# A change to a kernel

A Trainium2 kernel in raw Bass. Each change is traced through the code before it is run; then its result is given, and at the end why.

## The inputs

From the reference program:

~~~python
kernel_name = 'mk_hybrid_d1_jaxref_r8_484a71'
~~~

The reference program's inputs, by name, type and shape:

~~~text
L0_attn_a_x: float32 [4, 256, 512]
L0_attn_a_w_attn: float32 [1536, 512]
L0_attn_a_w_proj: float32 [512, 512]
L0_attn_a_adapter_wte: float32 [10, 512]
L0_attn_a_gating: float32 [1]
L0_attn_b_in_proj_w: float32 [18560, 512]
L0_attn_b_conv_w: float32 [10240, 1, 4]
L0_attn_b_conv_b: float32 [10240]
L0_attn_b_dt_bias: float32 [128]
L0_attn_b_A_log: float32 [128]
L0_attn_b_D: float32 [128]
L0_attn_b_norm_w: float32 [8192]
L0_attn_b_out_w: float32 [512, 8192]
L0_ffn_weight: float32 [512, 512]
L0_ffn_bias: float32 [512]
L0_ffn_centroids: float32 [64, 512]
L0_ffn_assignments: int32 [512]
~~~

## The kernel

This version passes the check below. Parts that the changes do not touch are left out, as marked.

~~~python
from contextlib import ExitStack
import numpy as np
import concourse.bass as bass
from concourse import mybir
F32 = mybir.dt.float32
F32R = mybir.dt.float32r
BF16 = mybir.dt.bfloat16
I32 = mybir.dt.int32
ALU = mybir.AluOpType
ACT = mybir.ActivationFunctionType
AX = mybir.AxisListType
P = 128
B, T, C = 4, 256, 512
ROWS = B * T
NT = ROWS // P
KT = C // P
EPS = 1e-5
MASKED = -1e30
HEADS, HD = 32, 16
# ... lines 20 to 23 left out
NCL = 64
# ... lines 25 to 27 left out
PAIRS = MH // 2 // MG
NXT = MH * MP // P
GHEADS = MH // MG
BLK = 3 * P
# ... lines 32 to 36 left out
def layernorm_stats(nc, dve, x, t, stats, mv, s, base):
    dve.bn_stats(stats[:, t, :], x[:, t, :]).then_inc(s["stat"], 1)
    dve.wait_ge(s["stat"], 2 * (base + t) + 1)
    dve.bn_aggr(mv[:, t, :], stats[:, t, :]).then_inc(s["stat"], 1)
def layernorm_rstd(pool, t, mv, mhalf, s, base):
    pool.wait_ge(s["stat"], 2 * (base + t + 1))
    pool.tensor_scalar(mv[:, t, 1:2], mv[:, t, 1:2], EPS, None, ALU.add).then_inc(s["veps"], 1)
    pool.wait_ge(s["veps"], base + t + 1)
    pool.tensor_tensor(mv[:, t, 1:2], mv[:, t, 1:2], mhalf[:, 0:1], ALU.pow).then_inc(s["rstd"], 1)
    pool.wait_ge(s["rstd"], base + t + 1)
# ... lines 47 to 49 left out
def build_layernorm(nc, sh, ctx, tag, bank0, n=NT, into=None, banks=2, xn=None):
    ln = Shared()
    ln.n = n
    ln.stats = ctx.enter_context(nc.sbuf_tensor(tag + "_stats", [P, NT, 6], F32))
    ln.mv = ctx.enter_context(nc.sbuf_tensor(tag + "_mv", [P, NT, 2], F32))
    ln.xn = xn
    if xn is None:
        ln.xn = ctx.enter_context(nc.sbuf_tensor(tag + "_xn", [P, 2, C], F32))
    ln.hi, ln.lo = into or [ctx.enter_context(nc.sbuf_tensor(tag + name, [P, KT, n * P], F32R))
                            for name in ("_xnT_hi", "_xnT_lo")]
    ln.bank0 = bank0
    ln.s = {k: sh.sem(f"{tag}_{k}") for k in ("stat", "veps", "rstd", "shift", "xn", "turned", "hi", "lo")}
# ... lines 62 to 70 left out
    def turn_pe(pe, t):
        pe.wait_ge(ln.s["xn"], t + 1)
        at_least(pe, ln.s["lo"], t + 1 - banks)
        for k in range(KT):
            last = pe.transpose(sh.ps[:, ln.bank0 + t % banks, k * P:(k + 1) * P],
                                ln.xn[:, t % 2, k * P:(k + 1) * P], sh.ident[:, :])
        last.then_inc(ln.s["turned"], 1)
    def place(t):
        return slice((t % ln.n) * P, (t % ln.n + 1) * P)
    def psum(t):
        return sh.ps[:, ln.bank0 + t % banks, :].rearrange("p (k c) -> p k c", k=KT)
    def hi_act(act, t):
        act.wait_ge(ln.s["turned"], t + 1)
        act.copy(ln.hi[:, :, place(t)], psum(t)).then_inc(ln.s["hi"], 1)
    def lo_dve(dve, t):
        dve.wait_ge(ln.s["hi"], t + 1)
        dve.tensor_tensor(ln.lo[:, :, place(t)], psum(t), ln.hi[:, :, place(t)].bitcast(F32),
                          ALU.subtract).then_inc(ln.s["lo"], 1)
    ln.stats_dve, ln.rstd_pool, ln.normalize_act = stats_dve, rstd_pool, normalize_act
    ln.turn_pe, ln.hi_act, ln.lo_dve, ln.place = turn_pe, hi_act, lo_dve, place
    return ln
def three_pass(pe, out, lhs, rhs, tiles=KT, fresh=True):
    for k in range(tiles):
        (lh, ll), (rh, rl) = lhs(k), rhs(k)
        pe.matmul(out, lh, rh, start=(fresh and k == 0), stop=False)
        pe.matmul(out, lh, rl, start=False, stop=False)
        last = pe.matmul(out, ll, rh, start=False, stop=(k == tiles - 1))
    return last
def build_attention(nc, sh, ins):
    with ExitStack() as ctx:
        def sb(name, shape, dt=F32):
            return ctx.enter_context(nc.sbuf_tensor("att_" + name, shape, dt))
        sem = lambda name: sh.sem("att_" + name)
        ps, x = sh.ps, sh.x
# ... lines 105 to 117 left out
        def isb(name, shape, dt=F32):
            return inner.enter_context(nc.sbuf_tensor("att_" + name, shape, dt))
        with inner:
# ... lines 121 to 134 left out
            made, misc = sem("made"), sem("misc_in")
# ... lines 136 to 139 left out
            turned, turn_out = sem("turned"), sem("turn_out")
# ... lines 141 to 155 left out
            def _(sp):
                def load_x(t):
                    sp.dma_start(x[:, t, :], ins["x"][t * P:(t + 1) * P, :]).then_inc(sh.x_arrived[t], 16)
# ... lines 159 to 183 left out
            def _(pool):
# ... lines 185 to 193 left out
                pool.memset(sh.mhalf[:, :], -0.5).then_inc(made, 1)
                pool.memset(sh.ident[:, :], 0.0).then_inc(made, 1)
                pool.memset(sh.zeros[:, :], 0.0).then_inc(made, 1)
                pool.wait_ge(made, 3)
                pool.affine_select(out=sh.ident[:, :], in_=sh.ident[:, :], compare_op=ALU.not_equal, fill=1.0,
                                   base=0, pattern=[[-1, P]], channel_multiplier=1).then_inc(made, 1)
# ... lines 200 to 207 left out
                for t in range(NT):
# ... lines 209 to 212 left out
                    if t == 0:
                        lo_split(8)
                        lo_split(10)
                        pool.affine_select(out=sh.mask_qk[:, :], in_=sh.zeros[:, :], compare_op=ALU.is_ge,
                                           fill=MASKED, base=0, pattern=[[-1, P]], channel_multiplier=1)\
                            .then_inc(made, 1)
                        pool.wait_ge(made, 4)
                        pool.tensor_copy(sh.ident16[:, :], sh.ident[:, :]).then_inc(made, 1)
# ... lines 221 to 234 left out
            def _(act):
                act.dma_start(cos[:, :, :], ins["cos"]).then_inc(misc, 16)
                act.dma_start(sin[:, :, :], ins["sin"]).then_inc(misc, 16)
                act.dma_start(gate[:, :], ins["gating"].partition_broadcast(P)).then_inc(misc, 16)
                def split_hi(n):
                    c, k = chunks[n]
                    act.wait_ge(w_in[n % NRAW], 16 * (n // NRAW + 1))
                    act.copy(wq_hi[:, c, k, :], wq_raw[:, n % NRAW, :]).then_inc(w_hi_done, 1)
# ... lines 243 to 247 left out
                def turn_to(dst, t, which, half):
                    act.wait_ge(turned, 4 * t + 2 * which + half + 1)
# ... lines 250 to 258 left out
                act.dma_start(pre_raw[:, :, 0:NPRE], ins["prefix_T"]).then_inc(misc, 16)
# ... lines 260 to 364 left out
            def _(pe):
# ... lines 366 to 373 left out
                def project(t, c, first, end):
# ... lines 375 to 377 left out
                    if first == 0:
                        if t == 0:
                            wait_lo(pe, KT * (c + 1))
# ... lines 381 to 386 left out
                        if c == 0:
                            pe.wait_ge(ln.s["lo"], t + 1)
# ... lines 389 to 392 left out
                def turn(t, which, half):
# ... lines 394 to 399 left out
                    last.then_inc(turned, 1)
                def scores(u):
                    b, hg = units[u]
                    if u == 0:
                        pe.wait_ge(made, 6)
# ... lines 405 to 427 left out
                pe.wait_ge(made, 4)
# ... lines 429 to 469 left out
                for g in range(HG):
                    last = pe.transpose(ps[:, 0, g * NPRE:(g + 1) * NPRE], ak_rows[:, 4 * g:4 * g + 4, :],
                                        sh.ident[0:NPRE, 0:NPRE])
                last.then_inc(ad_turned, 1)
        probs = sb("probs", [P, 3, 4, BLK])
        yT = sb("yT", [P, 2, HG, T])
        w_raw = sb("wp_raw", [P, 2, C])
        w_hi, w_lo = sb("wp_hi", [P, KT, C], F32R), sb("wp_lo", [P, KT, C], F32R)
# ... lines 478 to 484 left out
        y_hi, y_lo = sb("y_hi", [P, 2, KT, P], F32R), sb("y_lo", [P, 2, KT, P], F32R)
        wp_in = [sem(f"wp_in{k}") for k in range(KT)]
# ... lines 487 to 521 left out
        def _(sp):
            for k in range(KT):
                at_least(sp, wp_lo, k - 1)
                sp.dma_start(w_raw[:, k % 2, :], ins["w_proj_T"][k * P:(k + 1) * P, :]).then_inc(wp_in[k], 16)
        @block.gpsimd
        def _(pool):
# ... lines 528 to 533 left out
            for i in range(NI):
                pool.wait_ge(exped, i + 1)
                for cols in (slice(0, P), slice(T, BLK)):
                    diag = probs[:, i % 3, :, cols]
                    last = pool.affine_select(out=diag, in_=diag, compare_op=ALU.is_ge, fill=0.0, base=0,
                                              pattern=[[0, 4], [1, P]], channel_multiplier=-1)
                last.then_inc(causal, 1)
                if i < KT:
                    split_w(i)
        @block.scalar
        def _(act):
            for i in range(n_steps):
                if i < NI:
                    act.wait_ge(scored2, i + 1)
                    at_least(act, pv, i - 2)
                    act.activation(probs[:, i % 3, :, :], ps[:, 0:4, 0:BLK], ACT.Exp).then_inc(exped, 1)
# ... lines 550 to 555 left out
        def _(dve):
            def bank(n):
                return ps[:, 6 + n % 2, :]
            def run(stage, t):
                n = first_use[(stage, t)]
                dve.wait_ge(aux, n + uses[stage])
                if stage == "m_turn":
                    cols = qT[:, :, t * P:(t + 1) * P]
                    dve.tensor_tensor(cols, cols, bank(n)[:, 0:P].unsqueeze(1).broadcast_to([P, HG, P]),
                                      ALU.add).then_inc(aux_free, 1)
                elif stage == "a_scores":
# ... lines 567 to 572 left out
                elif stage == "a_turn":
# ... lines 574 to 581 left out
                elif stage == "a_values":
# ... lines 583 to 586 left out
                elif stage == "y_turn":
                    half_of = [bank(n + half).rearrange("p (h c) -> p h c", c=SLOT) for half in range(2)]
                    hs = [slice(16 * half, 16 * half + 16) for half in range(2)]
# ... lines 590 to 600 left out
                elif stage == "y_turn2":
                    src = bank(n).rearrange("p (k c) -> p k c", k=KT)
# ... lines 603 to 606 left out
                elif stage == "project":
# ... lines 608 to 610 left out
            for i in range(n_steps):
# ... lines 612 to 615 left out
                if 0 <= j < NI:
                    dve.wait_ge(pv, j + 1)
                    dve.tensor_copy(yT[:, (j // HG) % 2, j % HG, :], ps[:, 4 + j % 2, 0:T]).then_inc(pv_out, 1)
# ... lines 619 to 621 left out
        def _(pe):
            def scores(i):
# ... lines 624 to 627 left out
                for s in range(4):
                    out, r = ps[:, s, :], slice(32 * s, 32 * s + 32)
                    pe.matmul(out[:, 0:T], kT[r, hg, b * T:b * T + P], qT[r, hg, b * T:(b + 1) * T],
                              start=True, stop=False, skip_group_check=True)
                    last = pe.matmul(out[:, T:BLK], kT[r, hg, b * T + P:(b + 1) * T], qT[r, hg, b * T + P:(b + 1) * T],
                              start=False, stop=True, skip_group_check=True)
                last.then_inc(scored2, 1)
            def values(i):
# ... lines 636 to 638 left out
                for s in range(4):
                    out, h = ps[32 * s:32 * s + 32, 4 + i % 2, 0:T], 4 * hg + s
                    pe.matmul(out, v[:, 2 * b, h, :], probs[:, i % 3, s, 0:T], start=True, stop=False)
                    last = pe.matmul(out[:, P:T], v[:, 2 * b + 1, h, :], probs[:, i % 3, s, T:BLK],
                                     start=False, stop=True)
                last.then_inc(pv, 1)
            def run(stage, t):
                n = first_use[(stage, t)]
                b, tb = t // 2, slice((t % 2) * P, (t % 2 + 1) * P)
                if stage == "a_turn":
                    pe.wait_ge(a_exp, t + 1)
                elif stage == "a_values":
                    pe.wait_ge(aux_free, first_use[("a_turn", t)] + 1)
                elif stage == "y_turn":
                    pe.wait_ge(pv_out, HG * (b + 1))
                elif stage == "y_turn2":
                    pe.wait_ge(y_ready, t + 1)
                elif stage == "project":
                    pe.wait_ge(wp_lo, KT)
                    pe.wait_ge(aux_free, first_use[("y_turn2", t)] + 1)
                for part in range(uses[stage]):
                    at_least(pe, aux_free, n + part - 1)
                    out = ps[:, 6 + (n + part) % 2, :]
                    if stage == "m_turn":
                        last = pe.transpose(out[:, 0:P], qmax[:, t, :], sh.ident[:, :])
                    elif stage == "a_scores":
# ... lines 665 to 667 left out
                    elif stage == "a_turn":
                        for g in range(PG):
                            last = pe.transpose(out[0:8 * NPRE, g * P:(g + 1) * P], ea[:, t % 2, 8 * g:8 * g + 8, :],
                                                sh.ident[:, :])
                    elif stage == "a_values":
# ... lines 673 to 675 left out
                    elif stage == "y_turn":
                        for g in range(4):
                            last = pe.transpose(out[:, g * P:(g + 1) * P], yT[:, b % 2, 4 * part + g, tb],
                                                sh.ident[:, :])
                    elif stage == "y_turn2":
                        for k in range(KT):
                            last = pe.transpose(out[:, k * P:(k + 1) * P], y[:, t % 2, 8 * k:8 * k + 8, :],
                                                sh.ident[:, :])
                    elif stage == "project":
                        last = three_pass(pe, out, lambda k: (y_hi[:, t % 2, k, :], y_lo[:, t % 2, k, :]),
# ... lines 686 to 698 left out
                    run(*job)
SOFT = 8
def ffn_parts(nc, sh, ctx, tag, m, ln, logit_banks, dense_banks):
    f = Shared()
# ... lines 703 to 709 stand in the diff
    LAST = 2 * SOFT + 2
    def half_of(h):
        return slice(4 * h, 4 * h + 4)
    def logits_of(h):
        return ps[:, logit_banks[h], 0:4 * NCL].rearrange("p (t c) -> p t c", c=NCL)
    def w_high(act, k):
        act.wait_ge(f.w_in, 16)
        act.copy(m.w_hi[:, k, :], m.w_raw[:, k, :]).then_inc(f.w_hi_done, 1)
    def w_low(engine, k):
# ... lines 719 to 729 stand in the diff
            before_dense()
        at_least(pe, dense_read, t - len(dense_banks) + 1)
        bank = ps[:, dense_banks[t % len(dense_banks)], :]
        pe.matmul(bank, sh.two_ones[:, :], sh.bias_parts[:, :], start=True, stop=False)
        three_pass(pe, bank, lambda k: (ln.hi[:, k, ln.place(t)], ln.lo[:, k, ln.place(t)]),
                   lambda k: (m.w_hi[:, k, :], m.w_lo[:, k, :]), fresh=False).then_inc(dense, 1)
    def turn_best(pe, h):
        pe.wait_ge(sm, SOFT * h + 6)
        pe.transpose(ps[0:NCL, ln.bank0, h * P:(h + 1) * P], m.best[:, h, :], sh.ident[:, :]).then_inc(best_T, 1)
    def spread_mask(pe):
        pe.wait_ge(sm, LAST)
        pe.matmul(ps[:, ln.bank0 + 1, :], m.chosen, sh.one_hot[:, :], start=True, stop=True).then_inc(mask_ps, 1)
    def exp_half(act, h):
        act.wait_ge(sm, SOFT * h + 2)
        act.activation(m.prob[:, half_of(h), :], m.prob[:, half_of(h), :], ACT.Exp, scale=1.0 / TEMPERATURE)\
           .then_inc(ex, 1)
    def wait_x(engine, t):
        engine.wait_ge(f.x_odd if t % 2 else f.x_even, t // 2 + 1)
    def add_part(engine, t):
        engine.wait_ge(dense_read, t + 1)
        engine.tensor_tensor(x[:, t, :], x[:, t, :], m.part[:, t % 4, :], ALU.add)\
# ... lines 751 to 757 stand in the diff
                          m.row[:, 0, rows].unsqueeze(2).broadcast_to([P, 4, NCL]), ALU.subtract).then_inc(sm, 1)
    def best_half(dve, h):
        rows, prob = half_of(h), m.prob[:, half_of(h), :]
        dve.wait_ge(ex, h + 1)
        dve.tensor_reduce(m.row[:, 1, rows], prob, AX.X, ALU.add).then_inc(sm, 1)
        dve.wait_ge(sm, SOFT * h + 3)
        dve.reciprocal(m.row[:, 2, rows], m.row[:, 1, rows]).then_inc(sm, 1)
        dve.wait_ge(sm, SOFT * h + 4)
        dve.tensor_tensor(prob, prob, m.row[:, 2, rows].unsqueeze(2).broadcast_to([P, 4, NCL]), ALU.mult)\
           .then_inc(sm, 1)
        dve.wait_ge(sm, SOFT * h + 5)
        dve.tensor_reduce(m.best[:, h, :], prob.rearrange("p t c -> p c t"), AX.X, ALU.max).then_inc(sm, 1)
        dve.tensor_reduce(m.row[:, 0, rows], prob, AX.X, ALU.max).then_inc(sm, 1)
        dve.wait_ge(sm, SOFT * h + 7)
        dve.tensor_scalar(m.row[:, 3, rows], m.row[:, 0, rows], THRESHOLD, None, ALU.is_gt).then_inc(sm, 1)
    def cluster_mask(dve):
        dve.wait_ge(best_T, 2)
        dve.tensor_reduce(m.best_c, ps[0:NCL, ln.bank0, 0:2 * P], AX.X, ALU.max).then_inc(sm, 1)
        dve.wait_ge(sm, LAST - 1)
        dve.tensor_scalar(m.chosen, sh.zeros[0:NCL, :], m.best_c[:, 0:1], THRESHOLD, ALU.add, ALU.is_gt)\
           .then_inc(sm, 1)
# ... lines 779 to 781 left out
    def take_dense(dve, t):
        dve.wait_ge(dense, t + 1)
        if t >= 4:
            wait_x(dve, t - 4)
        dve.scalar_tensor_tensor(out=m.part[:, t % 4, :], in0=ps[:, dense_banks[t % len(dense_banks)], :],
                                 scalar=m.row[:, 3, t:t + 1], in1=m.mask, op0=ALU.mult, op1=ALU.mult)\
           .then_inc(dense_read, 1)
    def rows_pool(pool):
# ... lines 790 to 814 stand in the diff
            ln.stats_dve(dve, t)
        for t in range(NT):
            if t + 3 < NT:
# ... lines 818 to 827 stand in the diff
        cluster_mask(dve)
        for t in range(NT):
            take_dense(dve, t)
            if t % 2:
                add_part(dve, t)
    def rows_act(act, between):
        ln.normalize_act(act, 0)
        for t in range(NT):
# ... lines 836 to 844 stand in the diff
    return f
def build_ffn(nc, sh, ins):
    with ExitStack() as ctx:
        def sb(name, shape, dt=F32):
            return ctx.enter_context(nc.sbuf_tensor("ffn1_" + name, shape, dt))
        sem = lambda name: sh.sem("ffn1_" + name)
        m = Shared()
        m.w_raw, m.w_hi, m.w_lo = sb("w_raw", [P, KT, C]), sb("w_hi", [P, KT, C], F32R), sb("w_lo", [P, KT, C], F32R)
        m.prob, m.row, m.best = sb("prob", [P, NT, NCL]), sb("row", [P, 4, NT]), sb("best", [P, 2, NCL])
        m.best_c, m.chosen = sb("best_c", [NCL, 1])[:, :], sb("chosen", [NCL, P], BF16)[:, :]
# ... lines 855 to 861 stand in the diff
        bias_in, bias_done = sem("bias_in"), sem("bias_done")
        ln = build_layernorm(nc, sh, ctx, "ffn1_ln", 6)
        f = ffn_parts(nc, sh, ctx, "ffn1", m, ln, (2, 1), (3, 4, 5, 0, 2))
# ... lines 865 to 876 stand in the diff
            pool.wait_ge(bias_done, 1)
            pool.tensor_copy(sh.two_ones[:, :], two_ones[:, :]).then_inc(bias_done, 1)
            for t in range(4):
                ln.rstd_pool(pool, t)
            pool.wait_ge(c_done, 1)
            pool.tensor_tensor(sh.c_lo[:, :, :], c_raw[:, :, :], sh.c_hi[:, :, :].bitcast(F32), ALU.subtract)\
# ... lines 883 to 890 left out
            pool.affine_select(out=bias[:, :], in_=bias_high[:, :].bitcast(F32), compare_op=ALU.is_ge, fill=0.0,
                               base=0, pattern=[[0, C]], channel_multiplier=-1).then_inc(bias_done, 1)
            ln.rstd_pool(pool, 5)
            pool.affine_select(out=bias_low[:, :], in_=bias_low[:, :], compare_op=ALU.is_ge, fill=0.0,
                               base=-1, pattern=[[0, C]], channel_multiplier=1).then_inc(bias_done, 1)
            pool.wait_ge(bias_done, 6)
            pool.tensor_tensor(sh.bias_parts[:, :], bias[:, :], bias_low[:, :], ALU.add).then_inc(bias_done, 1)
            ln.rstd_pool(pool, 6)
            f.w_low(pool, 0)
            ln.rstd_pool(pool, 7)
# ... lines 901 to 907 stand in the diff
                .then_inc(hot, 1)
            f.rows_pool(pool)
        @block.scalar
        def _(act):
            def between(t):
                if t == 0:
                    act.wait_ge(c_in, 16)
                    act.copy(sh.c_hi[:, :, :], c_raw[:, :, :]).then_inc(c_done, 1)
                if 2 <= t < 2 + KT:
                    f.w_high(act, t - 2)
            f.rows_act(act, between)
# ... lines 919 to 922 left out
        def _(pe):
            def before_mask():
                pe.wait_ge(hot, 2)
            def before_logits():
                pe.wait_ge(c_done, 2)
            def before_dense():
                pe.wait_ge(bias_done, 7)
            f.rows_pe(pe, (), before_logits, before_dense, before_mask)
# ... lines 931 to 949 left out
def build_mixer(nc, sh, ins, out):
    with ExitStack() as ctx:
        def sb(name, shape, dt=F32):
            return ctx.enter_context(nc.sbuf_tensor("mix_" + name, shape, dt))
        sem = lambda name: sh.sem("mix_" + name)
        ps, x = sh.ps, sh.x
        w_stream, wo_stream = ins["w_in_stream"], ins["w_out_T"]
        cum_rows = nc.dram_tensor("cum_rows", (MH, ROWS), F32, kind="Internal").ap()
        xnT_hi = sb("xnT_hi", [P, KT, ROWS], F32R)
        xnT_lo = sb("xnT_lo", [P, KT, ROWS], F32R)
# ... lines 960 to 964 left out
        w_raw = sb("w_raw", [P, RAW, KT * P])
        w_split = sb("w_split", [P, 2, 2, KT, P], F32R)
# ... lines 967 to 978 left out
        with ExitStack() as inner:
            def isb(name, shape, dt=F32):
                return inner.enter_context(nc.sbuf_tensor("mdt_" + name, shape, dt))
            ln = build_layernorm(nc, sh, inner, "mln", 6, into=(xnT_hi, xnT_lo))
            wd_raw, wd_hi, wd_lo = isb("dt_raw", [P, KT, P]), isb("dt_hi", [P, KT, P], F32R), isb("dt_lo", [P, KT, P], F32R)
            head = isb("head", [MH, 3])
            z, e, s1, w2, pl = (isb(n, [MH, ROWS]) for n in ("z", "e", "s1", "w2", "poly"))
            dt, da, cum, ones = (isb(n, [MH, ROWS]) for n in ("dt", "da", "cum", "ones"))
            made, w_in, c_in, w_done = sem("dt_made"), sem("dt_w_in"), sem("dt_c_in"), sem("dt_w_done")
            proj, step, ex, moved = sem("dt_proj"), sem("dt_step"), sem("dt_exp"), sem("dt_moved")
            turned = sem("dt_turned")
# ... lines 990 to 992 left out
            def _(sp):
                sp.dma_start(wd_raw[:, :, :].rearrange("p k c -> p (k c)"), w_stream[0, :, :]).then_inc(w_in, 16)
                sp.dma_start(head[:, 0:1], ins["dt_bias"].unsqueeze(1)).then_inc(c_in, 16)
                sp.dma_start(head[:, 1:2], ins["A_log"].unsqueeze(1)).then_inc(c_in, 16)
                sp.dma_start(consts[:, :, :], ins["consts"]).then_inc(c_in, 16)
                sp.dma_start(lead_w[:, :], ins["lead_w"]).then_inc(c_in, 16)
                sp.dma_start(norm_w[:, :, :], ins["norm_w"]).then_inc(c_in, 16)
                for n in range(1, RAW + 1):
                    sp.dma_start(w_raw[:, n % RAW, :], w_stream[n, :, :]).then_inc(w_arrived[n % RAW], 16)
                sp.wait_ge(c_in, 5 * 16)
# ... lines 1003 to 1006 left out
            def _(pool):
# ... lines 1008 to 1014 left out
                pool.memset(ones[:, :], 1.0).then_inc(made, 1)
# ... lines 1016 to 1018 left out
            def _(act):
                ln.normalize_act(act, 0)
                for t in range(NT):
# ... lines 1022 to 1024 left out
                    if t == 1:
                        act.wait_ge(w_in, 16)
                        act.copy(wd_hi[:, :, :], wd_raw[:, :, :]).then_inc(w_done, 1)
                act.wait_ge(c_in, 5 * 16)
                act.activation(head[:, 2:3], head[:, 1:2], ACT.Exp).then_inc(ex, 1)
                for half in range(2):
                    cols = slice(half * 512, (half + 1) * 512)
                    act.wait_ge(proj, half + 1)
                    act.activation(e[:, cols], ps[:, half, :], ACT.Abs, bias=head[:, 0:1]).then_inc(ex, 1)
                    act.activation(z[:, cols], ps[:, half, :], ACT.Relu, bias=head[:, 0:1]).then_inc(ex, 1)
                act.wait_ge(ex, 5)
                act.activation(e[:, :], e[:, :], ACT.Exp, scale=-1.0).then_inc(ex, 1)
            @block.vector
            def _(dve):
# ... lines 1039 to 1049 left out
                dve.wait_ge(ex, 6)
# ... lines 1051 to 1063 left out
                dve.wait_ge(made, 1)
                for b in range(B):
                    tb = slice(b * T, (b + 1) * T)
                    chained(dve.tensor_tensor_scan(cum[:, tb], ones[:, tb], da[:, tb], 0.0, ALU.mult, ALU.add))
                for n in range(4):
                    dve.wait_ge(turned, n + 1)
# ... lines 1070 to 1073 left out
            def _(pe):
                for t in range(NT):
                    ln.turn_pe(pe, t)
                pe.wait_ge(w_done, 2)
                for half in range(2):
                    pe.wait_ge(ln.s["lo"], 4 * half + 4)
                    cols = slice(half * 512, (half + 1) * 512)
                    three_pass(pe, ps[:, half, :], lambda k: (wd_hi[:, k, :], wd_lo[:, k, :]),
                               lambda k: (xnT_hi[:, k, cols], xnT_lo[:, k, cols])).then_inc(proj, 1)
                pe.wait_ge(ex, 5)
                for n in (1, 2):
                    pe.wait_ge(w_lo_done, n)
                    for half in range(2):
                        cols = slice(half * 512, (half + 1) * 512)
                        three_pass(pe, ps[:, 2 * n - 2 + half, :],
                                   lambda k: (w_hi[:, n % 2, k, :], w_lo[:, n % 2, k, :]),
                                   lambda k: (xnT_hi[:, k, cols], xnT_lo[:, k, cols])).then_inc(projected, 1)
                for n in range(4):
                    pe.wait_ge(step, STEPS)
                    src = (dt, cum)[n // 2]
                    for j in range(4):
                        t = 4 * (n % 2) + j
                        last = pe.transpose(ps[:, 4 + n, j * P:(j + 1) * P], src[:, t * P:(t + 1) * P],
                                            sh.ident[:, :])
                    last.then_inc(turned, 1)
# ... lines 1099 to 1103 left out
        bcT = sb("bcT", [P, 2, ROWS])
        bT, cT = bcT[:, 0, :], bcT[:, 1, :]
        spread = sb("spread", [P, 2, B, BLK])
        cb = sb("cb", [P, B, BLK])
        decay = sb("decay", [P, 2, B, BLK])
        xT = sb("xT", [P, 2, ROWS])
        x_dt = sb("x_dt", [P, NT, P])
        gated = sb("gated", [P, 2, ROWS])
        g_hi, g_lo = sb("g_hi", [P, 4, ROWS], F32R), sb("g_lo", [P, 4, ROWS], F32R)
        square = sb("square", [P, ROWS])
        squares = sb("squares", [P, ROWS])
# ... lines 1115 to 1120 left out
        spread_in = [sem(f"spread_in{a}") for a in range(2)]
# ... lines 1122 to 1131 left out
        m = Shared()
        m.w_raw = flat(bcT[:, :, :], "a t").rearrange("p (k c) -> p k c", c=C)
        m.w_hi = flat(g_hi[:, 0:2, :], "s t").rearrange("p (k c) -> p k c", c=C)
        m.w_lo = flat(w_split[:, :, :, :, :], "h s k c").rearrange("p (k c) -> p k c", c=C)
        m.prob = flat(cb[:, :, :], "b c")[:, 0:NT * NCL].rearrange("p (t c) -> p t c", c=NCL)
# ... lines 1137 to 1142 stand in the diff
        f = ffn_parts(nc, sh, ctx, "ffn2", m, ln, (2, 3), (4, 5, 6, 7, 2))
        block = ctx.enter_context(nc.Block())
        def n_product(g, item):
            return LEAD + len(NEXT) * g + NEXT.index(item)
        def n_conv(g, item):
            return LEAD - 2 + len(CONVS) * g + CONVS.index(item)
        def n_gate(g, k):
            return 1 + PAIRS * g + k - 1
        def bank_of(item):
            return 2 * (NEXT.index(item) % 2)
# ... lines 1153 to 1156 left out
        def n_aux(g, use):
            if isinstance(g, int) and g == 0:
                return LEAD_AUX + AUX_FIRST.index(use)
            return LEAD_AUX + len(AUX_FIRST) - len(AUX) + len(AUX) * g + AUX.index(use)
# ... lines 1161 to 1166 left out
        def aux_of(use):
            return aux_bank(AUX.index(use))
# ... lines 1169 to 1177 left out
        def _(sp):
# ... lines 1179 to 1183 left out
                sp.dma_start(wo_raw[:, k % 2, :], wo_stream[bass.ds(PAIRS * g + k, 1), :, :])\
                    .then_inc(wo_arrived[k % 2], 16)
            def load_spread(g, k, a):
                head = GHEADS * g + 2 * k + a
# ... lines 1188 to 1194 stand in the diff
                    load_spread(g, 0, 0)
                    load_spread(g, 0, 1)
                w = ahead(last)
                for k in range(PAIRS):
                    more = not (last and k == PAIRS - 1)
                    mine = w[2 * k:2 * k + 2]
                    if last and k == 4:
                        sp.wait_ge(aux, n_aux(g, ("cb", B - 1)) + 1)
                        sp.dma_start(m.w_raw, ins["w_ffn_T"].rearrange("(k p) n -> p k n", p=P)).then_inc(f.w_in, 16)
# ... lines 1204 to 1222 left out
        def _(pool):
            def split_w(n, at, uses):
# ... lines 1225 to 1228 left out
                one = ones1[:, 0:1].unsqueeze(2).broadcast_to([P, KT, P])
# ... lines 1230 to 1241 left out
            def gate_pair(g, k):
                pair = PAIRS * g + k
                for half in range(2):
                    cols = slice(half * 512, (half + 1) * 512)
                    pool.wait_ge(silu_g, 2 * pair + half + 1)
                    pool.wait_ge(y_skip, 2 * pair + half + 1)
                    pool.tensor_tensor(gated[:, k % 2, cols], xT[:, k % 2, cols], gated[:, k % 2, cols], ALU.mult)\
                        .then_inc(y_gated, 1)
                for half in range(2):
                    cols = slice(half * 512, (half + 1) * 512)
                    pool.wait_ge(g_hi_done, 2 * pair + half + 1)
                    pool.tensor_tensor(g_lo[:, k % 4, cols], gated[:, k % 2, cols],
                                       g_hi[:, k % 4, cols].bitcast(F32), ALU.subtract).then_inc(g_lo_done, 1)
# ... lines 1255 to 1257 left out
                    pool.tensor_tensor(squares[:, :], squares[:, :], square[:, :], ALU.add).then_inc(summed, 1)
            def group_rstd(g, at):
                pool.wait_ge(aux_free, at)
                pool.tensor_tensor(rstd[:, :], rstd[:, :], sh.mhalf[:, 0:1].broadcast_to([P, NT]), ALU.pow)\
# ... lines 1262 to 1276 stand in the diff
                    mine = w[2 * k:2 * k + 2]
                    for dg, j in mine[:1]:
                        split_ahead(g, dg, j)
                    if k:
                        add_square(g, k - 1)
                    elif not first:
                        add_square(g - 1, PAIRS - 1)
# ... lines 1284 to 1297 stand in the diff
                            f.w_low(pool, j)
                    gate_pair(g, k)
                    if more:
                        causal(g, k + 1, 1)
# ... lines 1302 to 1314 left out
        def _(act):
# ... lines 1316 to 1326 left out
            def cur_conv(item):
                c = CONVS.index(item)
                return cur[:, c * MK + MK - 1:c * MK + MK], cur[:, len(CONVS) * MK + c:len(CONVS) * MK + c + 1]
            def exps(g, k, a, batches):
# ... lines 1331 to 1334 left out
                for b in batches:
                    act.activation(decay[:, a, b, 0:T], spread[:, a, b, 0:T], ACT.Exp,
                                   bias=cur_ncum[:, 2 * b, hc:hc + 1])
                    last = act.activation(decay[:, a, b, T:BLK], spread[:, a, b, T:BLK], ACT.Exp,
# ... lines 1339 to 1350 left out
            def high(g, k, first):
                if not (first and k < 4):
                    act.wait_ge(aux, slots_free(g, k))
                for half in range(2):
                    cols = slice(half * 512, (half + 1) * 512)
                    act.wait_ge(y_gated, 2 * (PAIRS * g + k) + half + 1)
                    act.activation(g_hi[:, k % 4, cols], gated[:, k % 2, cols], ACT.Identity).then_inc(g_hi_done, 1)
# ... lines 1358 to 1368 left out
            def body(g, first, last):
                act.wait_ge(cur_ready, g + 1)
                for k in range(PAIRS):
                    has_next = not (last and k == PAIRS - 1)
                    buf = (k + 1) % 2
                    if has_next:
                        w, bias = cur_conv(("x", k + 1))
                        tap = lambda half: tap0(n_product(g, ("x", k + 1)), xT[:, buf, :], w, bias, half)
# ... lines 1377 to 1386 left out
                    elif not first:
# ... lines 1388 to 1390 left out
                    if has_next:
                        silu_conv(n_conv(g, ("x", k + 1)), xT[:, buf, :])
# ... lines 1393 to 1398 left out
                    if not has_next:
                        act.wait_ge(aux, n_aux(g, ("out", k, 3)) + 1)
                        for j in range(KT):
# ... lines 1402 to 1412 left out
            for n, dst in ((1, bT), (2, cT), (3, xT[:, 0, :])):
# ... lines 1414 to 1416 left out
            for n, dst in ((1, bT[:, :]), (2, cT[:, :]), (3, xT[:, 0, :])):
# ... lines 1418 to 1425 left out
        def _(dve):
            def conv_taps(n_cv, dst, w, half, bank=0):
                dve.wait_ge(tapped, 2 * n_cv + half + 1)
                d = dst[:, half * 512:(half + 1) * 512].rearrange("p (b t) -> p b t", t=T)
                src = ps[:, bank + half, :].rearrange("p (b t) -> p b t", t=T)
                for shift in range(1, MK):
                    done = 6 * n_cv + 3 * half + shift
                    if shift > 1:
                        dve.wait_ge(convolved, done - 1)
                    dve.scalar_tensor_tensor(out=d[:, :, shift:T], in0=src[:, :, 0:T - shift],
                                             scalar=w[:, MK - 1 - shift:MK - shift], in1=d[:, :, shift:T],
# ... lines 1437 to 1444 left out
            def cur_w(item):
                c = CONVS.index(item)
# ... lines 1447 to 1451 left out
            def take_cb(g, batches):
                for b in batches:
                    dve.wait_ge(aux, n_aux(g, ("cb", b)) + 1)
                    dve.tensor_copy(cb[:, b, :], aux_of(("cb", b))[:, 0:BLK]).then_inc(aux_free, 1)
# ... lines 1456 to 1482 left out
            def body(g, first, last):
# ... lines 1484 to 1491 left out
                for k in range(PAIRS):
# ... lines 1493 to 1502 left out
                    if has_next:
                        conv_taps(n_conv(g, ("x", k + 1)), xT[:, (k + 1) % 2, :], cur_w(("x", k + 1)), 0)
# ... lines 1505 to 1508 left out
                    if has_next:
                        conv_taps(n_conv(g, ("x", k + 1)), xT[:, (k + 1) % 2, :], cur_w(("x", k + 1)), 1)
# ... lines 1511 to 1518 left out
                    for half in range(2):
                        dve.wait_ge(y_done, 2 * pair + half + 1)
                        cols = slice(half * 512, (half + 1) * 512)
                        dve.scalar_tensor_tensor(out=xT[:, k % 2, cols], in0=xT[:, k % 2, cols],
# ... lines 1523 to 1530 left out
            for n, dst in ((1, bT), (2, cT), (3, xT[:, 0, :])):
# ... lines 1532 to 1551 left out
        def _(pe):
            readers = [("conv", 0), ("conv", 1)]
            def product(n, at, reader):
# ... lines 1555 to 1557 left out
                for half in range(2):
# ... lines 1559 to 1562 left out
                    cols = slice(half * 512, (half + 1) * 512)
                    three_pass(pe, ps[:, 2 * ((at + 1) % 2) + half, :],
                               lambda k: (w_hi[:, at % 2, k, :], w_lo[:, at % 2, k, :]),
                               lambda k: (xnT_hi[:, k, cols], xnT_lo[:, k, cols])).then_inc(projected, 1)
            def next_product(g, item):
                product(n_product(g, item), LEAD + NEXT.index(item),
                        ("gate", n_gate(g, item[1])) if item[0] == "g" else ("conv", n_conv(g, item)))
            def turn_x(uses, conv, buf):
                pe.wait_ge(silu_x, conv + 1)
                for half in range(2):
                    at_least(pe, aux_free, uses + half - 1)
                    for j in range(4):
                        t = 4 * half + j
                        last = pe.transpose(aux_bank(half)[:, j * P:(j + 1) * P], xT[:, buf, t * P:(t + 1) * P],
                                            sh.ident[:, :])
                    last.then_inc(aux, 1)
            def out_rows(uses, pairs, s0, t, wait):
# ... lines 1580 to 1583 left out
                cols = slice(t * P, (t + 1) * P)
                three_pass(pe, aux_bank(t), lambda s: (g_hi[:, s0 + s, cols], g_lo[:, s0 + s, cols]),
# ... lines 1586 to 1601 left out
            def y_of_pair(g, k, first):
# ... lines 1603 to 1606 left out
                for half in range(2):
                    for b in (2 * half, 2 * half + 1):
                        for a in range(2):
                            out = ps[64 * a:64 * a + 64, 4 + half, (b % 2) * T:(b % 2 + 1) * T]
                            m = decay[:, a, b, :]
                            pe.matmul(out, x_dt[:, 2 * b, 64 * a:64 * a + 64], m[:, 0:T], start=True, stop=False)
                            last = pe.matmul(out[:, P:T], x_dt[:, 2 * b + 1, 64 * a:64 * a + 64], m[:, T:BLK],
# ... lines 1614 to 1619 left out
            def b_dot_c(g):
                pe.wait_ge(silu_x, n_conv(g, CONVS[0]))
                for b in range(B):
                    at_least(pe, aux_free, n_aux(g, ("cb", b)) - 1)
                    out = aux_of(("cb", b))
                    t0 = b * T
                    pe.matmul(out[:, 0:T], bT[:, t0:t0 + P], cT[:, t0:t0 + T], start=True, stop=False,
                              skip_group_check=True)
                    pe.matmul(out[:, T:BLK], bT[:, t0 + P:t0 + T], cT[:, t0 + P:t0 + T], start=False, stop=True,
# ... lines 1629 to 1661 left out
            turn_x(0, 2, 0)
            over_groups(pe, body)
            for t in range(NT):
                if t == 4:
                    sum_squares(MG - 1, TAIL + 4)
# ... lines 1667 to 1673 stand in the diff
        sh.enter = ctx.enter_context
        sh.held = []
        def sem(name):
            sh.held.append(nc.alloc_semaphore(name=name))
            return sh.held[-1]
        sh.sem = sem
        sb = lambda name, shape, dt=F32: ctx.enter_context(nc.sbuf_tensor(name, shape, dt))
        sh.ps = ctx.enter_context(nc.psum_tensor("ps", [P, 8, 512], F32))
        sh.x = sb("x", [P, NT, C])
        sh.ident, sh.ident16 = sb("ident", [P, P]), sb("ident16", [P, P], BF16)
        sh.zeros = sb("zeros", [P, P], BF16)
        sh.mask_qk = sb("mask_qk", [P, P], BF16)
        sh.mhalf = sb("minus_half", [P, 1])
        sh.x_arrived = [sh.sem(f"x_arrived{t}") for t in range(NT)]
        def end_of_phase():
            nc.clear_and_free_semaphores(sh.held)
            sh.held = []
# ... lines 1691 to 1697 stand in the diff
        end_of_phase()
        build_mixer(nc, sh, ins, out)
        end_of_phase()
def rope_tables():
    theta = (1.0 / np.float32(10000.0) ** (np.arange(0, HD, 2, dtype=np.float32) / np.float32(HD))).astype(np.float32)
    angle = np.outer(np.arange(T, dtype=np.float32), theta).astype(np.float32)
    angle = np.concatenate([angle, angle], axis=-1)
    place = lambda a: np.ascontiguousarray(a.astype(np.float32).reshape(2, P, HD).transpose(1, 0, 2))
    return place(np.cos(angle)), place(np.sin(angle))
def mixer_arrays(a):
    tiles = a["L0_attn_b_in_proj_w"].reshape(-1, P, KT, P).transpose(0, 3, 2, 1)
# ... lines 1709 to 1716 left out
    for g in range(MG):
# ... lines 1718 to 1720 left out
        consts[g, :, len(CONVS) * (MK + 1):] = skip[g].T
    return {
        "w_in_stream": tiles[order].reshape(len(order), P, KT * P),
        "w_out_T": a["L0_attn_b_out_w"].T.reshape(NXT, P, C),
# ... lines 1725 to 1730 left out
def kernel(**inputs):
# ... lines 1732 to 1735 left out
    arrays = {
        "x": a["L0_attn_a_x"].reshape(ROWS, C),
        "w_attn_T": a["L0_attn_a_w_attn"].T,
        "w_proj_T": a["L0_attn_a_w_proj"].T,
        "prefix_T": a["L0_attn_a_adapter_wte"].T.reshape(KT, P, NPRE).transpose(1, 0, 2),
        "gating": a["L0_attn_a_gating"],
        "cos": cos, "sin": sin,
        "w_ffn_T": a["L0_ffn_weight"].T,
        "centroids_T": a["L0_ffn_centroids"].T.reshape(KT, P, NCL).transpose(1, 0, 2),
# ... lines 1745 to 1749 left out
    ins, given = {}, {}
    for name, v in arrays.items():
        v = np.ascontiguousarray(v)
        given["in_" + name] = v
        ins[name] = nc.dram_tensor("in_" + name, v.shape, mybir.dt.from_np(v.dtype), kind="ExternalInput").ap()
    out = nc.dram_tensor("out_rows", (ROWS, C), F32, kind="ExternalOutput").ap()
    build(nc, ins, out)
    r = run_bass_kernel_spmd(nc, [given], core_ids=[0])
    return r.results[0]["out_rows"].reshape(B, T, C)
~~~

## The check

Each version is built for the chip and then run in the instruction-level simulator with its race detector on. The run must end, and the outputs must be finite and agree with the reference within bounds. A version can fail by a data race, a semaphore race, a deadlock, NaN or inf, wrong values, a read of memory that it has not written, or a refusal by the build. The simulator fills memory that was never written with NaN and refuses most reads of bytes that still belong to an earlier tile.

## Change 1, to the kernel above

~~~diff
--- before.py
+++ after.py
@@ -703,7 +703,8 @@
     ps, x = sh.ps, sh.x
     sem = lambda name: sh.sem(f"{tag}_{name}")
     f.w_in, f.w_hi_done, f.w_lo_done = sem("w_in"), sem("w_hi_done"), sem("w_lo_done")
-    logits, sm, ex, best_T = sem("logits"), sem("softmax"), sem("exp"), sem("best_T")
+    logits, logits_out, turned = sem("logits"), sem("logits_out"), sem("logits_turned")
+    sm, ex, best_T = sem("softmax"), sem("exp"), sem("best_T")
     mask_ps, masked = sem("mask_ps"), sem("masked")
     dense, dense_read = sem("dense"), sem("dense_read")
     f.x_even, f.x_odd = sem("x_even"), sem("x_odd")
@@ -719,11 +720,21 @@
         engine.wait_ge(f.w_hi_done, k + 1)
         engine.tensor_tensor(m.w_lo[:, k, :], m.w_raw[:, k, :], m.w_hi[:, k, :].bitcast(F32), ALU.subtract)\
               .then_inc(f.w_lo_done, 1)
-    def row_logits(pe, t):
-        pe.wait_ge(ln.s["lo"], t + 1)
-        three_pass(pe, ps[:, logit_banks[t // 4], (t % 4) * NCL:(t % 4 + 1) * NCL],
-                   lambda k: (ln.hi[:, k, ln.place(t)], ln.lo[:, k, ln.place(t)]),
-                   lambda k: (sh.c_hi[:, k, :], sh.c_lo[:, k, :])).then_inc(logits, 1)
+    def half_logits(pe, h):
+        pe.wait_ge(ln.s["lo"], 4 * h + 4)
+        cols = slice(h * 512, (h + 1) * 512)
+        three_pass(pe, ps[:, logit_banks[h], :], lambda k: (sh.c_hi[:, k, :], sh.c_lo[:, k, :]),
+                   lambda k: (ln.hi[:, k, cols], ln.lo[:, k, cols])).then_inc(logits, 1)
+    def copy_logits(act, h):
+        act.wait_ge(logits, h + 1)
+        act.copy(m.logits_T[:, h * 512:(h + 1) * 512], ps[0:NCL, logit_banks[h], :]).then_inc(logits_out, 1)
+    def turn_logits(pe, h):
+        pe.wait_ge(logits_out, h + 1)
+        for j in range(4):
+            t = 4 * h + j
+            last = pe.transpose(ps[:, logit_banks[h], j * NCL:(j + 1) * NCL], m.logits_T[:, t * P:(t + 1) * P],
+                                sh.ident[0:NCL, 0:NCL])
+        last.then_inc(turned, 1)
     def dense_rows(pe, t, before_dense):
         if t == 0:
             pe.wait_ge(f.w_lo_done, KT)
@@ -751,7 +762,7 @@
               .then_inc(f.x_odd if t % 2 else f.x_even, 1)
     def centre_half(dve, h):
         rows = half_of(h)
-        dve.wait_ge(logits, 4 * h + 4)
+        dve.wait_ge(turned, h + 1)
         dve.tensor_reduce(m.row[:, 0, rows], logits_of(h), AX.X, ALU.max).then_inc(sm, 1)
         dve.wait_ge(sm, SOFT * h + 1)
         dve.tensor_tensor(m.prob[:, rows, :], logits_of(h),
@@ -790,25 +801,34 @@
         for t in range(0, NT, 2):
             add_part(pool, t)
     def rows_pe(pe, early, before_logits, before_dense, before_mask):
+        def dense(t):
+            if t < NT:
+                dense_rows(pe, t, before_dense)
+        done = 0
         ln.turn_pe(pe, 0)
-        for t in range(NT):
-            if t + 1 < NT:
-                ln.turn_pe(pe, t + 1)
-            if t == 0:
+        for t in range(1, NT):
+            ln.turn_pe(pe, t)
+            if t == 5:
                 before_logits()
-            row_logits(pe, t)
-            if t in early:
-                dense_rows(pe, early.index(t), before_dense)
-            if t == NT - 1:
-                turn_best(pe, 0)
-        n = len(early)
-        for t in range(n, NT):
-            dense_rows(pe, t, before_dense)
-            if t == n + 1:
-                turn_best(pe, 1)
-            if t == n + 2 - (n > 2):
-                before_mask()
-                spread_mask(pe)
+                half_logits(pe, 0)
+            elif t in early:
+                dense(done)
+                done += 1
+            if t == 6:
+                turn_logits(pe, 0)
+        half_logits(pe, 1)
+        dense(done)
+        turn_logits(pe, 1)
+        turn_best(pe, 0)
+        dense(done + 1)
+        dense(done + 2)
+        turn_best(pe, 1)
+        if done < 2:
+            dense(done + 3)
+        before_mask()
+        spread_mask(pe)
+        for t in range(done + 3 + (done < 2), NT):
+            dense(t)
     def rows_dve(dve, row_of_x, before_mask):
         for t in range(3):
             row_of_x(t)
@@ -818,10 +838,8 @@
                 row_of_x(t + 3)
                 ln.stats_dve(dve, t + 3)
             ln.lo_dve(dve, t)
-            if t == 5:
-                centre_half(dve, 0)
-            if t == 6:
-                best_half(dve, 0)
+        centre_half(dve, 0)
+        best_half(dve, 0)
         centre_half(dve, 1)
         best_half(dve, 1)
         before_mask()
@@ -836,9 +854,11 @@
             if t + 1 < NT:
                 ln.normalize_act(act, t + 1)
             ln.hi_act(act, t)
+            between(t)
             if t == 6:
-                exp_half(act, 0)
-            between(t)
+                copy_logits(act, 0)
+        exp_half(act, 0)
+        copy_logits(act, 1)
         exp_half(act, 1)
     f.w_high, f.w_low, f.wait_x = w_high, w_low, wait_x
     f.rows_pool, f.rows_pe, f.rows_dve, f.rows_act = rows_pool, rows_pe, rows_dve, rows_act
@@ -855,7 +875,8 @@
         m.mask, m.part = sb("mask", [P, C])[:, :], sb("part", [P, 4, C])
         bias, bias_low = sb("bias", [2, C]), sb("bias_low", [2, C])
         bias_high, two_ones = sb("bias_high", [2, C], F32R), sb("two_ones", [2, P])
-        c_raw = sb("c_raw", [P, KT, NCL])
+        c_raw = sb("c_raw", [P, KT, P])
+        m.logits_T = sb("logits_T", [NCL, ROWS])
         assigned, assigned_f = sb("assigned", [NCL, C], I32), sb("assigned_f", [NCL, C])
         cluster_id = sb("cluster_id", [NCL, 1])
         c_in, misc, made, c_done, hot = sem("c_in"), sem("misc_in"), sem("made"), sem("c_done"), sem("hot")
@@ -865,12 +886,14 @@
         block = ctx.enter_context(nc.Block())
         @block.sync
         def _(sp):
-            sp.dma_start(c_raw[:, :, :], ins["centroids_T"]).then_inc(c_in, 16)
+            sp.wait_ge(made, 1)
+            sp.dma_start(c_raw[:, :, 0:NCL], ins["centroids_T"]).then_inc(c_in, 16)
             sp.dma_start(bias[:, :], ins["ffn_bias"].partition_broadcast(2)).then_inc(bias_in, 16)
             sp.dma_start(m.w_raw[:, :, :], ins["w_ffn_T"].rearrange("(k p) n -> p k n", p=P)).then_inc(f.w_in, 16)
             sp.dma_start(assigned[:, :], ins["assignments"].partition_broadcast(NCL)).then_inc(misc, 16)
         @block.gpsimd
         def _(pool):
+            pool.memset(c_raw[:, :, :], 0.0).then_inc(made, 1)
             pool.iota(cluster_id[:, :], pattern=[[0, 1]], base=0, channel_multiplier=1,
                       allow_small_or_imprecise_dtypes=True).then_inc(made, 1)
             pool.memset(two_ones[:, :], 1.0).then_inc(bias_done, 1)
@@ -901,7 +924,7 @@
             for k in range(1, KT):
                 f.w_low(pool, k)
             pool.wait_ge(misc, 16)
-            pool.wait_ge(made, 1)
+            pool.wait_ge(made, 2)
             pool.tensor_copy(assigned_f[:, :], assigned[:, :]).then_inc(hot, 1)
             pool.wait_ge(hot, 1)
             pool.tensor_scalar(sh.one_hot[:, :], assigned_f[:, :], cluster_id[:, 0:1], None, ALU.is_equal)\
@@ -1137,6 +1160,7 @@
         m.row, m.best = sb("ffn_row", [P, 4, NT]), sb("ffn_best", [P, 2, NCL])
         m.best_c, m.chosen = sb("ffn_best_c", [NCL, 1])[:, :], sb("ffn_chosen", [NCL, P], BF16)[:, :]
         m.mask = xT[:, 0, 0:C]
+        m.logits_T = xT[0:NCL, 1, :]
         m.part = flat(gated[:, :, :], "s t").rearrange("p (s c) -> p s c", c=C)
         ln = build_layernorm(nc, sh, ctx, "ffn2_ln", 0, into=(xnT_hi, xnT_lo),
                              xn=square[:, :].rearrange("p (s c) -> p s c", c=C))
@@ -1188,7 +1212,6 @@
                 at_least(sp, exped, head - 1)
                 row = cum_rows[bass.ds(head, 1), :].broadcast_to([P, ROWS]).rearrange("p (b t) -> p b t", t=T)
                 sp.dma_start(spread[:, a, :, 0:T], row).then_inc(spread_in[a], 16)
-                sp.dma_start(spread[:, a, :, T:BLK], row[:, :, P:T]).then_inc(spread_in[a], 16)
             def body(g, first, last):
                 if first:
                     load_wo(g, 0)
@@ -1262,15 +1285,15 @@
                     .then_inc(rstd_done, 1)
             def causal(g, k, a):
                 for b in range(B):
-                    diag = spread[:, a, b, :].rearrange("p (i c) -> p i c", c=P)[:, 0::2, :]
-                    last = pool.affine_select(out=diag, in_=diag, compare_op=ALU.is_ge, fill=MASKED, base=0,
-                                              pattern=[[0, 2], [1, P]], channel_multiplier=-1)
+                    blocks = spread[:, a, b, :].rearrange("p (i c) -> p i c", c=P)
+                    last = pool.affine_select(out=blocks[:, 0::2, :], in_=blocks[:, 0:2, :], compare_op=ALU.is_ge,
+                                              fill=MASKED, base=0, pattern=[[0, 2], [1, P]], channel_multiplier=-1)
                 last.then_inc(selected, 1)
             def body(g, first, last):
                 w = ahead(last)
                 if first:
                     for a in range(2):
-                        pool.wait_ge(spread_in[a], 32)
+                        pool.wait_ge(spread_in[a], 16)
                         causal(g, 0, a)
                 for k in range(PAIRS):
                     more = not (last and k == PAIRS - 1)
@@ -1284,14 +1307,14 @@
                     if k == 1 and not first:
                         group_rstd(g - 1, n_aux(g, ("var", 1)) + 1)
                     if more:
-                        pool.wait_ge(spread_in[0], 32 * (PAIRS * g + k + 2))
+                        pool.wait_ge(spread_in[0], 16 * (PAIRS * g + k + 2))
                     wo_low(g, k)
                     if more:
                         causal(g, k + 1, 0)
                     for dg, j in mine[1:]:
                         split_ahead(g, dg, j)
                     if more:
-                        pool.wait_ge(spread_in[1], 32 * (PAIRS * g + k + 2))
+                        pool.wait_ge(spread_in[1], 16 * (PAIRS * g + k + 2))
                     else:
                         pool.wait_ge(projected, 2 * (N_PRODUCTS - 1))
                         for j in range(KT):
@@ -1667,7 +1690,7 @@
                 out_rows(TAIL + t + 2 * (t // 4), PAIRS * MG, 2, t, t % 4 == 0)
             pe.wait_ge(silu_g, 2 * PAIRS * MG)
             pe.wait_ge(y_skip, 2 * PAIRS * MG)
-            f.rows_pe(pe, (2, 4, 6), lambda: None, lambda: None, lambda: None)
+            f.rows_pe(pe, (1, 2, 3, 6), lambda: None, lambda: None, lambda: None)
 def build(nc, ins, out):
     with ExitStack() as ctx:
         sh = Shared()
@@ -1691,7 +1714,7 @@
             nc.all_engine_barrier()
         build_attention(nc, sh, ins)
         end_of_phase()
-        sh.c_hi, sh.c_lo = sb("c_hi", [P, KT, NCL], F32R), sb("c_lo", [P, KT, NCL], F32R)
+        sh.c_hi, sh.c_lo = sb("c_hi", [P, KT, P], F32R), sb("c_lo", [P, KT, P], F32R)
         sh.one_hot = sb("one_hot", [NCL, C], BF16)
         sh.bias_parts, sh.two_ones = sb("bias_parts", [2, C], F32R), sb("two_ones", [2, P], F32R)
         build_ffn(nc, sh, ins)
~~~

### Trace

1. Hunks in order.
- Semaphores `logits_out` and `turned` are added.
- `row_logits` becomes `half_logits`, `copy_logits` and `turn_logits`. They touch `logit_banks[h]`, `m.logits_T`, `c_hi` and `c_lo`.
- `centre_half` waits on `turned` instead of `logits`.
- `rows_pe` is reordered and gains an inner `dense(t)`.
- `rows_dve` and `rows_act` move the softmax halves to after the loop.
- In ffn1, `c_raw` widens to 128 columns with a Pool memset, `logits_T` is new, SP waits on `made`, and the later `made` wait rises to 2.
- In the mixer, `m.logits_T` is a view of `xT` buffer 1.
- The second spread DMA is removed, `causal` reads blocks 0:2 and writes 0::2, and the `spread_in` counts are halved.
- ffn2's `early` goes from (2, 4, 6) to (1, 2, 3, 6).
- `c_hi` and `c_lo` widen.

2. Centroid padding. Pool memsets all of `c_raw` and increments `made`. SP does `sp.wait_ge(made, 1)` and then loads columns 0:64, adding 16 to `c_in`. ACT waits for `c_in` 16 before copying all 128 columns. The memset therefore precedes the DMA, and both precede the copy. Columns 64:128 hold zero. The iota is the second `made` increment, and the later wait is 2. The counts agree.

3. Shapes of the logits. `half_logits` has a stationary operand [128, 128], a moving operand [128, 512] and an output of 512 fp32, which is one bank. ACT copies `ps[0:NCL, bank, :]` to 64 partitions of fp32 in SBUF. `turn_logits` takes [64, 128] with a 64×64 identity and writes [128, 64] at columns 64j. For h=1 the columns are 512:1024, inside ROWS. The operands are legal. `turn_logits` waits `logits_out` h+1, so the bank is read before it is overwritten. `centre_half(h)` waits `turned` h+1, and the last transpose carries that increment.

4. Does the inner name `dense` hide the semaphore that `dense_rows` increments? `dense_rows` is a sibling closure and resolves `dense` in `ffn_parts`. Only `rows_pe` sees the function.

5. Spread. The blocks are 128 columns each, of 384. The first DMA fills blocks 0 and 1. The removed DMA put `row[:, :, P:T]`, block 1's data, into block 2. The new select maps block 0 to 0 and block 1 to 2, both of shape [128, 2, 128], so every byte of block 2 has a writer. Each load now adds 16. The waits are 16 at first, then 32 for k=0 of group 0, and 16·(PAIRS·g+k+2) generally. One load per pair per `a` gives that number. The reload is held by `at_least(sp, exped, head - 1)`, and Pool's write of block 2 follows that reload. This hunk closes.

6. `rows_pe` in ffn1, `early` = (). The turns run 0..5, then `half_logits(0)` waits lo≥4. Turn 6 follows, then `turn_logits(0)`, turn 7, and `half_logits(1)`, which waits lo≥8. Only then comes dense(0). Every dense tile reads finished `ln.hi` and `ln.lo`. Bank 2, shared by logits half 0 and dense(4), is first written by dense(4) after `turn_best(0)`, whose `pe.wait_ge(sm, SOFT * h + 6)` needs `centre_half(0)` complete. ffn1 closes.

7. Is there a cycle? ACT at t=6 runs `hi_act(6)` and then `copy_logits(0)`, which waits logits≥1. PE issued that group at t=5, needing lo≥4. PE then waits `logits_out` 1 before turn 7, and ACT has already normalized tile 7. DVE's `lo_dve(7)` follows turn 7. Everything advances.

8. `rows_pe` in ffn2, `early` = (1, 2, 3, 6). First trips: `turn_pe(0)`; at t=1 `turn_pe(1)`, then `dense(0)`. What holds dense(0) until tile 0 of `ln.hi` and `ln.lo` is written? `turn_pe(1)` has `pe.wait_ge(ln.s["xn"], 2)` and `at_least(pe, ln.s["lo"], t + 1 - banks)`, which is at least 0 and so empty. `dense_rows(0)` waits `f.w_lo_done` KT, then runs `before_dense` (here `lambda: None`), then `at_least(dense_read, -4)`. None of these counts `hi` or `lo`. The matmuls then read `ln.hi[:, k, ln.place(0)]` and `ln.lo[:, k, ln.place(0)]`.

9. Who writes those bytes? `hi_act(0)` does, on ACT after turned≥1, and `lo_dve(0)` on DVE after hi≥1. ACT issues `normalize_act(1)` before `hi_act(0)`, so the xn≥2 seen by PE precedes `hi_act(0)`. The weight lows are Pool work started in the mixer's last pair and say nothing about this layernorm. PE's read of tile 0 and the writes by ACT and DVE are unordered. The removed `row_logits` carried `pe.wait_ge(ln.s["lo"], t + 1)`, and with `early` at (2, 4, 6) that wait covered every early dense tile. `half_logits` keeps it only for whole halves, from t=5.

10. Middle trips. At t=2, `turn_pe(2)` waits lo≥1, but dense(1) needs lo≥2. At t=3 the wait is lo≥2, and dense(2) needs 3. Both are short by one. At t=6, dense(3) needs 4 and has it from `half_logits(0)`. So three dense tiles read unguarded operands. `xnT_hi` and `xnT_lo` hold the mixer's old normalized rows, so those reads meet finite stale data, not unwritten NaN.

11. Last trip. `done` is 4 after the loop. Then `half_logits(1)` and `dense(4)` run before `turn_best(0)`. dense(4) uses `dense_banks[4]` = 2, which is ffn2's `logit_banks[0]`. Its guard is `at_least(dense_read, 0)`, empty. The lo≥8 wait in `half_logits(1)` is met as `lo_dve(7)` ends, just before DVE starts `centre_half(0)`, which reads bank 2 twice. PE's write and DVE's reads are unordered on the same bank and quadrants. The Trainium skill's PSUM page says that such an overlap of engines raises a collision and should be semaphore-guarded by bank and quadrant. This is a second fault of the same kind.

12. `m.logits_T` overlays `xT[0:64, 1, :]`. PE reads the view in the transposes, long after the pair products. The release of its last mixer readers rests partly on omitted lines, so nothing is concluded there.

13. Weighing. ffn1 and the spread change look sound, and no operand is illegal. The first fault met is dense(0) of ffn2 reading `ln.hi` and `ln.lo` tile 0 with no wait for their writers. It stands on every schedule, since no semaphore connects them. Dense(1) and dense(2) repeat it, and the bank 2 overwrite follows. Wrong values could result too, but the race detector should report the unordered accesses first. The forecast is a data race.

Verdict before the run: it fails with a data race (chance of passing: 3 in 100).

### Result

The version failed with a data race.

~~~text
RaceCondition: Single-core race (core 0)
READ(mix_xnT_hi) without proper synchronization with prior op WRITE(mix_xnT_hi) which is Activation instruction #1949, but this READ is only synchronized with Activation instructions through #1948.
Prior Instruction I-7732 : ACT TensorCopy wait:S[ffn2_ln_turned]>=1 out=[dt.float32r@mix_xnT_hi_set:[[4096, 128], [1024, 4], [1, 128]]] in=[dt.float32@ps_set:[[4096, 128], [1, 512]]]  update:S[ffn2_ln_hi]++1
Current Instruction I-12584 :  PE Matmult out=[dt.float32@ps_set+2048:[[4096, 128], [1, 512]]] in=[dt.float32r@mix_g_hi_set:[[4096, 128], [1, 512]], dt.float32r@mix_xnT_hi_set:[[4096, 128], [1, 128]]] start_tensor_calc=False stop_tensor_calc=False tile_size=(128, 128) tile_position=(0, 0) 
~~~

## Trying a fix

Steps 8 and 9 found it: `hi_act(0)` is Activation #1949 (I-7732); PE's synchronization ends at #1948, matching `normalize_act(1)`. I-12584 is `dense(0)`: `ps_set+2048` is bank 4. Four early tiles also cause step 11's bank 2 overlap and make `dense(5)` await `dense_read` before `turn_best(1)`: deadlock.

~~~diff
--- before.py
+++ after.py
@@ -1691,5 +1691,5 @@
             pe.wait_ge(silu_g, 2 * PAIRS * MG)
             pe.wait_ge(y_skip, 2 * PAIRS * MG)
-            f.rows_pe(pe, (1, 2, 3, 6), lambda: None, lambda: None, lambda: None)
+            f.rows_pe(pe, (3, 6), lambda: None, lambda: None, lambda: None)
 def build(nc, ins, out):
     with ExitStack() as ctx:
~~~

At trip 3 `turn_pe` waits lo≥2, covering `dense(0)`; at trip 6 `half_logits(0)` has waited lo≥4, covering `dense(1)`. With `done` at 2, `dense(4)` follows `turn_best(0)`, whose sm≥6 ends the bank 2 reads, and only five dense tiles precede `spread_mask`, so none awaits `dense_read`. No count or space changes. The remaining risk is the `xT` overlay's releases, which likely hold through `y_gated`. Chance of passing: 88 in 100.

The patched version passed the check.

The run confirms that two early dense tiles at trips 3 and 6 leave no race and let the kernel finish; the patched version was not run on a chip. The deadlock at `dense(5)` follows from the code, and no run showed it. The patch cures the fault and gives up two of the four early dense tiles. `dense_rows` still has no `lo` wait of its own, so the order of its early tiles rests on the trip numbers.

## Why change 1 failed

A read on another engine needs a wait that counts its writer or an increment ordered after that writer; the message and the waits in the code give that rule. Before the change, `row_logits(t)` waited for `lo` t+1 ahead of each early dense tile. A chip could be harmed too: the Trainium skill's overview page calls unsynchronized engine access to one memory a real hazard, and `dense(0)` could use the mixer's old rows.

The trace in hindsight. The forecast of a data race was right. Step 8 decided it, with step 9 supplying the order of `xn`.

The second fault in step 11, `dense(4)` writing bank 2 while DVE reads it in `centre_half(0)`, was not run to a message. In the patched version `done` ends at 2, so `dense(4)` is `dense(done + 2)`, after `turn_best(0)`. A `lo` wait alone would have left that fault.

Step 11 stopped at `dense(4)` and missed the next call. With `done` at 4, `dense(5)` waits for `dense_read` 1. `take_dense` gives that count only after `cluster_mask`, which waits for `best_T` 2, and `turn_best(1)` stands behind `dense(5)` on PE.

Step 12 met omitted lines and concluded nothing; the patched version keeps that view, and the simulator raised nothing there.

To carry over. When a change removes or moves a step whose wait also covered later work on the same queue, recompute for each trip of the later work what the remaining waits guarantee about its operands. Do the same for a PSUM bank shared between that work and an earlier result that is still being read, and check that no wait on a freed bank stands ahead of the step that leads to its release.
